# A change to a kernel

A Trainium2 kernel in raw Bass. Each change is traced through the code before it is run; then its result is given, and at the end why.

## The inputs

From the reference program:

~~~python
kernel_name = 'mk_conv_preact_d2_conv_nhwc128_r2_2c2d84'
~~~

The reference program's inputs, by name, type and shape:

~~~text
x: float32 [1, 256, 256, 64]
L0_conv_mask: float32 [1, 256, 256]
L0_conv_ln_in_w: float32 [64]
L0_conv_ln_in_b: float32 [64]
L0_conv_w_ap: float32 [64, 64]
L0_conv_b_ap: float32 [64]
L0_conv_w_ag: float32 [64, 64]
L0_conv_b_ag: float32 [64]
L0_conv_w_bp: float32 [64, 64]
L0_conv_b_bp: float32 [64]
L0_conv_w_bg: float32 [64, 64]
L0_conv_b_bg: float32 [64]
L0_conv_w_g: float32 [64, 64]
L0_conv_b_g: float32 [64]
L0_conv_w_z: float32 [64, 64]
L0_conv_b_z: float32 [64]
L0_conv_ln_out_w: float32 [64]
L0_conv_ln_out_b: float32 [64]
L1_conv_alpha_in: float32 [1]
L1_conv_beta_in: float32 [1]
L1_conv_W_la: float32 [64, 64]
L1_conv_b_la: float32 [64]
L1_conv_W_ga: float32 [64, 64]
L1_conv_b_ga: float32 [64]
L1_conv_W_lb: float32 [64, 64]
L1_conv_b_lb: float32 [64]
L1_conv_W_gb: float32 [64, 64]
L1_conv_b_gb: float32 [64]
L1_conv_alpha_o: float32 [1]
L1_conv_beta_o: float32 [1]
L1_conv_W_go: float32 [64, 64]
L1_conv_b_go: float32 [64]
L1_conv_W_lo: float32 [64, 64]
L1_conv_b_lo: float32 [64]
~~~

## The kernel

This version passes the check below. Parts that the changes do not touch are left out, as marked.

~~~python
import numpy as np
from contextlib import ExitStack
import concourse.bass as bass
from concourse import mybir
ROWS = 256
COLS = 256
CH = 64
P = 128
ROW = 2 * CH
GR = 4
NG = ROWS // GR
BANK = 512
CHUNK = 16
NQ = CH // CHUNK
LOAD_ROWS = 16
LOAD_SLOTS = 4
LG = LOAD_ROWS // GR
BR = 32
BG = BR // GR
NB = ROWS // BR
HR = 16
HG = HR // GR
HS = 4
AHEAD = 4
SPREAD_LAG = 5
TG = 16
NT = NG // TG
QW = 4 * 2 * CHUNK
W_G = NQ * QW
W_Z = W_G + ROW
W_N = W_Z + ROW
EPS = 1e-5
SEL = 32 * 2 + 2 + 2 * (TG - 1) + 30
C_ID, C_GM, C_ONES, C_E0, C_NE0, C_N = 0, 128, 256, 384, 385, 386
L_CM, L_DROP, L_SEL, L_ECOL, L_BSEL, L_N = 0, 128, 256, 384, 512, 640
V_LNW, V_LNB, V_OW, V_OB, V_AI, V_BI, V_AO, V_BO, V_N = range(9)
def build(nc, x, mask, w0, w1, bias0, bias1, vecs, consts, norm_consts, spread, ones3, out):
    f32 = mybir.dt.float32
    bf16 = mybir.dt.bfloat16
    ALU = mybir.AluOpType
    ACT = mybir.ActivationFunctionType
    ds = bass.ds
    x_tok = x[0].rearrange("r (p q) c -> p r (q c)", q=2)
    out_tok = out[0].rearrange("r (p q) c -> p r (q c)", q=2)
    p_dram = nc.dram_tensor("p_scratch", [P, CH // 2, 2 * ROWS * 2], f32, kind="Internal").ap()
    p_blocks = p_dram.rearrange("p c (q r e) -> p (c q) (r e)", q=2, e=2)
    x1_dram = nc.dram_tensor("x1_scratch", [P, ROWS, ROW], f32, kind="Internal").ap()
    ctx = ExitStack()
    with ctx:
        def sb(name, cols, dt=f32):
            return ctx.enter_context(nc.sbuf_tensor(name, [P, cols], dt))
        def sem(name):
            return ctx.enter_context(nc.semaphore(name))
        XT = ctx.enter_context(nc.sbuf_tensor("XT", [P, ROWS, P], f32))
        AB = sb("AB", 2 * 2 * CHUNK * ROWS)
        CF = sb("CF", C_N)
        RAW = sb("RAW", W_N)
        EFF = sb("EFF", W_N)
        BROW = sb("BROW", ROW, bf16)
        ONES3 = sb("ONES3", P, bf16)
        MS = sb("MS", 2 * BANK)
        S1 = sb("S1", BANK)
        WK = sb("WK", 7 * BANK)
        REC = sb("REC", 6 * NG)
        rows_tmp = sb("rows_tmp", 2 * ROWS // 4)
        VEC = sb("VEC", V_N)
        T = sb("T", 24)
        PS = ctx.enter_context(nc.psum_tensor("PS", [P, 8, BANK], f32))
        ident = CF[:, C_ID:C_ID + P]
        group_mean = CF[:, C_GM:C_GM + P]
        ones = CF[:, C_ONES:C_ONES + P]
        bias_all = RAW[:, 0:W_Z]
# ... lines 73 to 75 left out
        def part(n):
            nonlocal at
            at += n
            return AB[:, at - n:at]
        NCF = part(L_N)
# ... lines 81 to 91 left out
        ab = AB[:, :].rearrange("p (q k r) -> p q k r", q=2, r=ROWS)
        ptb = AB[:, 0:2 * CH * BR * 2].rearrange("p (s m n) -> p s m n", s=2, n=2 * BR)
        xb = AB[:, 2 * CH * BR * 2:4 * CH * BR * 2].rearrange("p (s r m) -> p s r m", s=HS, m=ROW)
# ... lines 95 to 97 left out
        biased = [WK[:, 0:BANK], WK[:, BANK:2 * BANK], WK[:, 6 * BANK:7 * BANK], S1[:, :]]
        pn = WK[:, 0:2 * BANK].rearrange("p (s r m) -> p s r m", s=2, m=ROW)
        pt = WK[:, 2 * BANK:4 * BANK].rearrange("p (s n) -> p s n", s=2)
        sg = [WK[:, 4 * BANK:5 * BANK], WK[:, 5 * BANK:6 * BANK], MS[:, 0:BANK], MS[:, BANK:2 * BANK]]
# ... lines 102 to 136 left out
        proj_done = [sem(f"proj_done{layer}") for layer in range(2)]
        sig_done = sem("sig_done")
        msk_done = sem("msk_done")
        bias_added = sem("bias_added")
        gate_bias_added = sem("gate_bias_added")
        prod_done = [sem(f"prod_done{layer}") for layer in range(2)]
        ein_done = sem("ein_done")
# ... lines 144 to 147 left out
        p_in = [sem(f"p_in{s}") for s in range(2)]
        xb_in = [sem(f"xb_in{s}") for s in range(HS)]
        xb_stored = [sem(f"xb_stored{s}") for s in range(HS)]
        pn_done = sem("pn_done")
        tb_done = sem("tb_done")
        pt_ready = sem("pt_ready")
        g_done = sem("g_done")
        sg_done = sem("sg_done")
        z_done = sem("z_done")
        y_done = sem("y_done")
        xadd_done = sem("xadd_done")
        x1tr_done = sem("x1tr_done")
        x1t_ready = sem("x1t_ready")
        N_CONSTS = 6
        block = ctx.enter_context(nc.Block())
        def rounds(eng, body, n, peeled, last=None):
            for i in range(peeled):
                body(i)
            with eng.Fori(peeled, n if last is None else n - 1) as i:
                body(i)
            if last is not None:
                last(n - 1)
        def reached(eng, semaphore, value):
            if not isinstance(value, int) or value > 0:
                eng.wait_ge(semaphore, value)
        @block.sync
        def _(sp):
            def load_x(row, s):
                for h in range(2):
                    sp.dma_start(xs[:, s, h * LOAD_ROWS // 2:(h + 1) * LOAD_ROWS // 2, :],
                                 x_tok[:, ds(row + h * LOAD_ROWS // 2, LOAD_ROWS // 2), :]).then_inc(xs_in[s], 16)
            sp.dma_start(CF[:, :], consts).then_inc(ident_in, 16)
            load_x(0 * LOAD_ROWS, 0)
# ... lines 181 to 184 left out
            load_x(3 * LOAD_ROWS, 3)
            with sp.Fori(1, ROWS // LOAD_ROWS // LOAD_SLOTS) as t4:
                for s in range(LOAD_SLOTS):
                    row = sp.snap(t4 * (LOAD_SLOTS * LOAD_ROWS) + s * LOAD_ROWS)
                    sp.wait_ge(tr_done, t4 * (LG * LOAD_SLOTS) + LG * (s + 1 - LOAD_SLOTS))
                    load_x(row, s)
            for dst, src in ((NCF, norm_consts), (VEC[:, :], vecs), (RAW[:, :], w0),
                             (brow0[0:2, :], bias0), (spread_sb, spread), (ONES3[:, :], ones3)):
                sp.dma_start(dst, src).then_inc(consts_in, 16)
            for layer in range(2):
                if layer == 0:
                    sp.wait_ge(small_out, 4)
                    sp.dma_start(RAW[:, :], w1).then_inc(raw1_in, 16)
                source, sink = (x_tok, x1_dram) if layer == 0 else (x1_dram, out_tok)
                def store_pair(q, pair):
                    at_pair = q * (CHUNK // 2) + pair
                    if not isinstance(q, int):
                        at_pair = sp.snap(at_pair)
                    sp.wait_ge(st_ready, q * CHUNK + (2 * pair + 2 + CH * layer))
                    sp.dma_start(p_dram[:, ds(at_pair, 1), :],
                                 st[:, pair % 2].rearrange("p n e -> p (n e)").unsqueeze(1)
                                 ).then_inc(p_stored[pair % 2], 16)
                def load_p(row, s, quarters):
                    for h in quarters:
                        sp.dma_start(ptb[:, s, h * CH // 4:(h + 1) * CH // 4, :],
                                     p_blocks[:, h * CH // 4:(h + 1) * CH // 4, ds(row * 2, 2 * BR)]
                                     ).then_inc(p_in[s], 16)
                def load_rows(row, s):
                    for h in range(2):
                        sp.dma_start(xb[:, s, h * HR // 2:(h + 1) * HR // 2, :],
                                     source[:, ds(row + h * HR // 2, HR // 2), :]).then_inc(xb_in[s], 16)
                def store_rows(row, s):
                    sp.dma_start(sink[:, ds(row, HR), :], xb[:, s]).then_inc(xb_stored[s], 16)
                with sp.Fori(0, NQ - 1) as q:
                    for pair in range(CHUNK // 2):
                        store_pair(q, pair)
                for pair in range(CHUNK // 2):
                    store_pair(NQ - 1, pair)
                    if pair == 1:
                        sp.wait_ge(ein_done, CH * layer + CH - CHUNK + 2 * pair + 2)
                        load_rows(0, 0)
                    if pair == 3:
                        sp.wait_ge(ein_done, CH * layer + CH - CHUNK + 2 * pair + 2)
                        for s in range(2):
                            sp.wait_ge(p_stored[s], 16 * (CH // 4 * layer + (CH - CHUNK) // 4))
                    if 3 <= pair < 6:
                        load_p(0, 0, (pair - 3,))
                for s in range(2):
                    sp.wait_ge(p_stored[s], 16 * (CH // 4) * (layer + 1))
                load_p(0, 0, (3,))
                load_rows(HR, 1)
                load_p(BR, 1, range(4))
                load_rows(2 * HR, 2)
                load_rows(3 * HR, 3)
                def block(b2, s, more):
                    for h in range(2):
                        slot = 2 * s + h
                        if isinstance(b2, int):
                            row = b2 * (2 * BR) + s * BR + h * HR
                            row_in, p_row = row + HS * HR, row + 2 * BR
                            groups = (row + HR) // GR + NG * layer
                            stores = 16 * (b2 + 1 + NB // 2 * layer)
                        else:
                            row = sp.snap(b2 * (2 * BR) + (s * BR + h * HR))
                            row_in = sp.snap(b2 * (2 * BR) + (s * BR + h * HR + HS * HR))
                            p_row = sp.snap(b2 * (2 * BR) + (s * BR + 2 * BR))
                            groups = sp.snap(b2 * (2 * BG) + ((s * BR + h * HR + HR) // GR + NG * layer))
                            tiles = sp.snap(b2 * (2 * BG) + ((s + 1) * BG + NG * layer))
                            stores = sp.snap(b2 * 16 + 16 * (1 + NB // 2 * layer))
                        sp.wait_ge(xadd_done, groups)
                        store_rows(row, slot)
                        if more:
                            if h == 0:
                                sp.wait_ge(tb_done, tiles)
                                load_p(p_row, s, range(4))
                            sp.wait_ge(xb_stored[slot], stores)
                            if layer == 0:
                                sp.wait_ge(x1tr_done, groups)
                            load_rows(row_in, slot)
                with sp.Fori(0, NB // 2 - 1) as b2:
                    for s in range(2):
                        block(b2, s, True)
                for s in range(2):
                    block(NB // 2 - 1, s, False)
                if layer == 0:
                    sp.wait_ge(xadd_done, NG)
                    sp.dma_start(brow1[0:2, :], bias1).then_inc(brow1_in, 16)
                for s in range(HS):
                    sp.wait_ge(xb_stored[s], 16 * (NB // 2) * (layer + 1))
        @block.tensor
        def _(pe):
            def mm(dst, lhsT, rhs, start=True, stop=True):
                return nc.tensor.matmul(dst, lhsT, rhs, start=start, stop=stop)
            pe.wait_ge(ident_in, 16)
            def transpose_loads(t4):
                for s in range(LOAD_SLOTS):
                    for u in range(LG):
                        g = s * LG + u
                        if u == 0:
                            pe.wait_ge(xs_in[s], t4 * 32 + 32)
                        reached(pe, xt_ready, t4 * (LG * LOAD_SLOTS) + (g - 3))
                        for r in range(GR):
                            last = nc.tensor.transpose(PS[:, g % 4, r * P:(r + 1) * P], xs[:, s, u * GR + r, :], ident)
                        last.then_inc(tr_done, 1)
            transpose_loads(0)
            pe.wait_ge(mask_in, 16)
            for q in range(2):
                for h in range(2):
                    src = maskn.rearrange("p (h c q) -> p h q c", h=2, q=2)[:, h, q]
                    last = nc.tensor.transpose(PS[:, 7, (2 * q + h) * P:(2 * q + h + 1) * P], src, ident)
            last.then_inc(mask_tr, 1)
            with pe.Fori(1, ROWS // LOAD_ROWS // LOAD_SLOTS) as t4:
                transpose_loads(t4)
            smalls = [0]
            def small(pairs):
                smalls[0] += 1
                pe.wait_ge(small_in, smalls[0])
                for args in pairs:
                    last = mm(*args)
                last.then_inc(small_out, 1)
            pe.wait_ge(mask_ready, 1)
            small([(PS[:, 7, 0:1], group_mean, T[:, 0:1])])
# ... lines 307 to 311 left out
            def fold_weights():
                small([(PS[:, 5, :], drop, wW[:, 0:BANK], True, False),
                       (PS[:, 5, :], lnb_col, RAW[:, 0:BANK], False, False),
                       (PS[:, 5, :], bsel, brow0[0:2, 0:BANK], False, True),
                       (PS[:, 6, 0:P], drop, wW[:, W_G:W_Z], True, False),
                       (PS[:, 6, 0:P], lnb_col, RAW[:, W_G:W_Z], False, False),
                       (PS[:, 6, 0:P], bsel, brow0[0:2, W_G:W_Z], False, True),
                       (PS[:, 6, P:2 * P], cm, wW[:, W_Z:W_N]),
                       (PS[:, 6, 2 * P:3 * P], lnb_all, RAW[:, W_Z:W_N], True, False),
                       (PS[:, 6, 2 * P:3 * P], ones[0:2, :], brow0[0:2, W_Z:W_N], False, True)])
            def spread_rstd(t, u):
                if u == 0:
                    pe.wait_ge(rb_ready, t + 1)
                reached(pe, zn_done, t * TG + max(u - 1, 0))
                mm(PS[:, 5 + u % 2, :], spread_sb[:, u * P:(u + 1) * P], parts3).then_inc(bc_done, 1)
# ... lines 327 to 349 left out
            for layer in range(2):
                free = sqp_ready if layer == 0 else st_ready
                def project(q, g):
                    bank = PS[:, g % 4, :]
                    n = q * NG + (g - 3)
                    if layer == 0:
                        reached(pe, prod_done[0], n)
                    else:
                        reached(pe, bias_added, n)
                    for r in range(GR):
                        last = mm(bank[:, r * QW:(r + 1) * QW], XT[:, g * GR + r, :], EFF[:, ds(q * QW, QW)])
                    last.then_inc(proj_done[layer], 1)
                def chunk(q):
                    for g in range(AHEAD, NG):
                        project(q, g)
                    for g in range(AHEAD):
                        project(q + 1, g)
                    pe.wait_ge(prod_done[layer], q * NG + NG)
                    for c in range(CHUNK):
                        reached(pe, free, q * CHUNK + (max(c - 3, 0) + CH * layer))
                        for jq in range(2):
                            for kq in range(2):
                                last = mm(PS[:, 4 + c % 4, jq * ROWS:(jq + 1) * ROWS],
                                          ab[:, kq, 2 * c + 1, jq::2], ab[:, kq, 2 * c, :], kq == 0, kq == 1)
                        last.then_inc(ein_done, 1)
                pe.wait_ge(folded, layer + 1)
                for g in range(AHEAD):
# ... lines 377 to 394 left out
                base = NG * layer
                pe.wait_ge(free, CH * (layer + 1) if layer == 1 else CH)
                for step in range(NG + 3):
                    g = step
                    if g < NG:
                        pe.wait_ge(pn_done, base + g + 1)
                        reached(pe, pt_ready, base + g - 1)
                        for r in range(GR):
                            last = nc.tensor.transpose(PS[:, 4 + g % 2, r * P:(r + 1) * P], pn[:, g % 2, r, :], ident)
                        last.then_inc(tb_done, 1)
                    if AHEAD <= g < NG:
                        pe.wait_ge(sg_done if layer == 0 else gate_bias_added, g - 1)
                        for r in range(GR):
                            last = mm(PS[:, g % 2, r * P:(r + 1) * P], XT[:, g * GR + r, :], EFF[:, W_G:W_Z])
                        last.then_inc(g_done, 1)
                    g = step - 1
                    if 0 <= g < NG:
                        pe.wait_ge(pt_ready, base + g + 1)
                        reached(pe, y_done, base + g - 1)
                        bank = PS[:, 6 + g % 2, :]
                        mm(bank, ONES3[:, :], BROW[:, :].unsqueeze(1).to_broadcast([P, GR, ROW]), True, False)
                        for r in range(GR):
                            last = mm(bank[:, r * P:(r + 1) * P], pt[:, g % 2, r * P:(r + 1) * P], w_out,
                                      False, r == GR - 1)
                        last.then_inc(z_done, 1)
                    g = step - 3
                    if layer == 0 and 0 <= g < NG:
                        pe.wait_ge(xadd_done, g + 1)
                        if g < 2:
                            pe.wait_ge(sg_done, g + 3)
                        reached(pe, x1t_ready, g - 1)
                        for r in range(GR):
                            row = g * GR + r
                            last = nc.tensor.transpose(PS[:, 2 + g % 2, r * P:(r + 1) * P],
                                                       xb[:, row // HR % HS, row % HR, :], ident)
                        last.then_inc(x1tr_done, 1)
                if layer == 0:
                    pe.wait_ge(x1t_ready, NG)
                    small([(PS[:, 7, 0:1], group_mean, T[:, 0:1])])
                    small([(PS[:, 7, 2:3], group_mean, T[:, 3:4])])
                    small([(PS[:, 7, 4:6], ones, T[:, 10:12])])
        @block.scalar
        def _(act):
            def transposed(t4):
                for g in range(LG * LOAD_SLOTS):
                    n = t4 * (LG * LOAD_SLOTS) + g
                    act.wait_ge(tr_done, n + 1)
                    nc.scalar.activation(XT[:, ds(n * GR, GR), :].rearrange("p r n -> p (r n)"), PS[:, g % 4, :],
                                         ACT.Copy).then_inc(xt_ready, 1)
            transposed(0)
# ... lines 445 to 448 left out
            def root(n, dst, src):
                act.wait_ge(var_ready, n)
                nc.scalar.activation(dst, src, ACT.Sqrt).then_inc(std_ready, 1)
            root(1, T[:, 5:6], T[:, 4:5])
            act.wait_ge(norm_ready, 1)
            def centred(t):
                for u in range(TG):
                    n = t * TG + u
                    act.wait_ge(mm1_done, n + 1)
                    nc.scalar.activation(XT[:, ds(n * GR, GR), :].rearrange("p r n -> p (r n)"), PS[:, u % 4, :],
                                         ACT.Identity, bias=T[:, 15:16], scale=CF[:, C_NE0:C_NE0 + 1]
                                         ).then_inc(zc_done, 1)
                    reached(act, mm2_done, n - 1)
                    nc.scalar.activation(sq[:, u % 2], PS[:, u % 4, :], ACT.Square, bias=T[:, 14:15]
                                         ).then_inc(sq_ready, 1)
                root(t + 2, sd[0:96, :], ve[0:96, :])
# ... lines 465 to 467 left out
            for layer in range(2):
                base = NQ * NG * layer
                def gates(q, g4):
                    for u in range(4):
                        n = q * NG + (g4 * 4 + u)
                        if layer == 0:
                            act.wait_ge(proj_done[0], n + 1)
                            reached(act, prod_done[0], n - 3)
                            nc.scalar.activation(
                                sig[:, u], PS[:, u, :].rearrange("p (t k) -> p t k", k=4 * CHUNK)[:, :, 0:2 * CHUNK],
                                ACT.Sigmoid).then_inc(sig_done, 1)
                        else:
                            act.wait_ge(bias_added, n + 1)
                            tile = biased[u].rearrange("p (t k) -> p t k", k=4 * CHUNK)[:, :, 0:2 * CHUNK]
                            nc.scalar.activation(tile, tile, ACT.Sigmoid).then_inc(sig_done, 1)
                def chunk(q, last=False):
                    with act.Fori(1, NG // 4) as g4:
                        gates(q, g4)
                    if not last:
                        gates(q + 1, 0)
                    for c in range(CHUNK):
                        s = (c // 2) % 2
                        act.wait_ge(ein_done, q * CHUNK + (c + 1 + CH * layer))
                        if c % 2 == 0:
                            reached(act, p_stored[s], q * (16 * CHUNK // 4) + 16 * (c // 4 + CH // 4 * layer))
# ... lines 493 to 507 left out
                def finish_steps(g0, n_steps, lo):
                    for k in range(n_steps):
                        g = g0 + k
                        if lo[0] <= k < lo[1]:
                            act.wait_ge(tb_done, g + (1 + base))
                            reached(act, z_done, g + (base - 1))
                            if layer == 1:
                                nc.scalar.activation(pt[:, k % 2], PS[:, 4 + k % 2, :], ACT.Identity,
                                                     bias=T[:, 8:9], scale=T[:, 6:7]).then_inc(pt_ready, 1)
                            else:
                                nc.scalar.activation(pt[:, k % 2], PS[:, 4 + k % 2, :], ACT.Copy
                                                     ).then_inc(pt_ready, 1)
                                ahead = isinstance(g, int) and g < AHEAD
                                if ahead:
                                    act.wait_ge(proj_done[0], NQ * NG + g + 1)
                                else:
                                    act.wait_ge(g_done, g - (AHEAD - 1))
                                reached(act, xadd_done, g - 3)
                                nc.scalar.activation(sg[k % 4], PS[:, k if ahead else k % 2, :], ACT.Sigmoid
                                                     ).then_inc(sg_done, 1)
                        if layer == 1 and lo[2] <= k < lo[3]:
                            act.wait_ge(gate_bias_added, g)
                            tile = sg[(k - 1) % 4]
                            nc.scalar.activation(tile, tile, ACT.Sigmoid).then_inc(sg_done, 1)
                        if layer == 0 and lo[2] <= k < lo[3]:
                            h = g - 4
                            act.wait_ge(x1tr_done, h + 1)
                            nc.scalar.activation(XT[:, ds(h * GR, GR), :].rearrange("p r n -> p (r n)"),
                                                 PS[:, 2 + k % 2, :], ACT.Copy).then_inc(x1t_ready, 1)
# ... lines 537 to 541 left out
                if layer == 0:
                    root(NT + 3, T[:, 5:6], T[:, 4:5])
                    root(NT + 4, T[:, 17:18], T[:, 16:17])
        @block.gpsimd
        def _(pool):
            pool.wait_ge(mask_ready, 1)
            with pool.Fori(0, NQ) as q:
                with pool.Fori(0, NG // 4) as g4:
                    for u in range(4):
                        pool.wait_ge(sig_done, q * NG + (g4 * 4 + (u + 1)))
                        rows = maskT[:, :, ds(g4 * (4 * GR) + u * GR, GR)].rearrange("p q r -> p r q")
                        tile = sig[:, u].rearrange("p (r q) k -> p r q k", q=2)
                        nc.gpsimd.tensor_tensor(tile, tile, rows.unsqueeze(3).to_broadcast([P, GR, 2, 2 * CHUNK]),
                                                ALU.mult).then_inc(msk_done, 1)
            for layer in range(2):
                if layer == 1:
                    def products(q, g4):
                        for u in range(4):
                            n = q * NG + (g4 * 4 + u)
                            pool.wait_ge(sig_done, n + (1 + NQ * NG))
                            v = biased[u].rearrange("p (r q k) -> p q k r", q=2, k=4 * CHUNK)
                            nc.gpsimd.tensor_tensor(ab[:, :, :, ds(g4 * (4 * GR) + u * GR, GR)], v[:, :, 2 * CHUNK:4 * CHUNK, :],
                                                    v[:, :, 0:2 * CHUNK, :], ALU.mult).then_inc(prod_done[1], 1)
                    for s in range(HS):
                        pool.wait_ge(xb_stored[s], 16 * (NB // 2))
                    with pool.Fori(0, NQ) as q:
                        pool.wait_ge(ein_done, q * CHUNK + CH)
                        products(q, 0)
                        with pool.Fori(1, NG // 4) as g4:
                            products(q, g4)
                base = NG * layer
                with pool.Fori(0, NB // 2) as b2:
                    for s in range(HS):
                        pool.wait_ge(xb_in[s], b2 * 32 + 32 * (1 + NB // 2 * layer))
                        for u in range(HG):
                            g = s * HG + u
                            pool.wait_ge(y_done, b2 * (2 * BG) + (g + 1 + base))
                            rows = xb[:, s, u * GR:(u + 1) * GR, :].rearrange("p r m -> p (r m)")
                            nc.gpsimd.tensor_tensor(rows, rows, sg[g % 4], ALU.add).then_inc(xadd_done, 1)
        @block.vector
        def _(dve):
            steps = [0]
            counts = {"small": 0}
            def step(ins):
                steps[0] += 1
                ins.then_inc(dve_step, 1)
                dve.wait_ge(dve_step, steps[0])
            def answer():
                counts["small"] += 1
                dve.wait_ge(small_out, counts["small"])
            def col(i):
                return T[:, i:i + 1]
            V = nc.vector
            def final(ins, semaphore, value):
                ins.then_inc(semaphore, 1)
                dve.wait_ge(semaphore, value)
            def rsqrt(dst, var, std, n, tmp_):
                dve.wait_ge(std_ready, n)
                step(V.reciprocal(dst, std))
                step(V.scalar_tensor_tensor(tmp_, dst, -0.5, dst, ALU.mult, ALU.mult))
                step(V.tensor_tensor(tmp_, tmp_, var, ALU.mult))
                return V.scalar_tensor_tensor(dst, tmp_, 1.5, dst, ALU.add, ALU.mult)
            def group_norm(n):
                V.bn_aggr(T[:, 0:2], REC[:, :]).then_inc(small_in, 1)
                answer()
                step(V.tensor_copy(col(2), PS[:, 7, 0:1]))
                step(V.tensor_tensor(col(7), col(0), col(2), ALU.subtract))
                V.scalar_tensor_tensor(col(3), col(7), col(7), col(1), ALU.mult, ALU.add).then_inc(small_in, 1)
                answer()
                V.tensor_scalar(col(4), PS[:, 7, 2:3], EPS, None, ALU.add).then_inc(var_ready, 1)
                step(rsqrt(col(6), col(4), col(5), n, col(7)))
                step(V.scalar_tensor_tensor(col(8), col(2), -1.0, col(6), ALU.mult, ALU.mult))
            def split3(dst, src, done):
                step(V.tensor_copy(dst[0:1, :], src[0:1, :]))
                step(V.tensor_copy(spare_bf, src))
                step(V.tensor_tensor(spare, src, spare_bf, ALU.subtract))
                step(V.tensor_copy(dst[32:33, :], spare[32:33, :]))
                step(V.tensor_copy(spare_bf, spare))
                step(V.tensor_tensor(spare, spare, spare_bf, ALU.subtract))
                done(V.tensor_copy(dst[64:65, :], spare[64:65, :]))
# ... lines 622 to 625 left out
            def record(t4):
                for g in range(LG * LOAD_SLOTS):
                    n = t4 * (LG * LOAD_SLOTS) + g
                    dve.wait_ge(xt_ready, n + 1)
                    V.bn_stats(REC[:, ds(n * 6, 6)], XT[:, ds(n * GR, GR), :].rearrange("p r n -> p (r n)")
                               ).then_inc(bn_done, 1)
# ... lines 632 to 649 left out
            def normalise(t):
                dve.wait_ge(mm2_done, t * TG + TG)
                V.tensor_scalar(ve[0:96, :], PS[0:96, 4, :], EPS, None, ALU.add).then_inc(var_ready, 1)
                dve.wait_ge(std_ready, t + 2)
                r, w = rt[0:96, :], tmp[0:96, :]
# ... lines 655 to 666 left out
                for u in range(TG):
                    n = t * TG + u
                    dve.wait_ge(bc_done, n + 1)
                    tile = XT[:, ds(n * GR, GR), :].rearrange("p r n -> p (r n)")
                    V.tensor_tensor(tile, tile, PS[:, 5 + u % 2, :], ALU.mult).then_inc(zn_done, 1)
            CHAIN = 10
            made = [0]
            def chain(t, ins):
                made[0] += 1
                ins.then_inc(dve_chain, 1)
                dve.wait_ge(dve_chain, t * CHAIN + made[0])
            def normalise_round(t):
                made[0] = 0
                normalise(t)
                assert made[0] == CHAIN
            rounds(dve, normalise_round, NT, 1)
            for layer in range(2):
                def products(q, g4):
                    for u in range(4):
                        n = q * NG + (g4 * 4 + u)
                        dve.wait_ge(msk_done, n + 1)
                        v = PS[:, u, :].rearrange("p (r q k) -> p q k r", q=2, k=4 * CHUNK)
                        w = sig[:, u].rearrange("p (r q) k -> p q k r", q=2)
                        V.tensor_tensor(ab[:, :, :, ds(g4 * (4 * GR) + u * GR, GR)], v[:, :, 2 * CHUNK:4 * CHUNK, :],
                                        w, ALU.mult).then_inc(prod_done[0], 1)
                def add_biases(q, g4):
                    for u in range(4):
                        n = q * NG + (g4 * 4 + u)
                        dve.wait_ge(proj_done[1], n + 1)
                        reached(dve, prod_done[1], n - 3)
                        bias = bias_all[:, ds(q * QW, QW)].unsqueeze(1).to_broadcast([P, GR, QW])
                        V.tensor_tensor(biased[u].rearrange("p (r m) -> p r m", m=QW),
                                        PS[:, u, :].rearrange("p (r m) -> p r m", m=QW), bias, ALU.add
                                        ).then_inc(bias_added, 1)
                def chunk(q, last=False):
                    if layer == 0:
                        with dve.Fori(0, NG // 4) as g4:
# ... lines 704 to 709 left out
                    for c in range(CHUNK):
                        s = (c // 2) % 2
                        dve.wait_ge(st_ready, q * CHUNK + (c + 1 + CH * layer))
                        if layer == 0:
                            reached(dve, acc_done, q * CHUNK + c)
                            V.tensor_tensor(S1[:, :], S1[:, :], st[:, s, :, c % 2], ALU.add).then_inc(s1_done, 1)
                            dve.wait_ge(sqp_ready, q * CHUNK + (c + 1))
                            dve.wait_ge(s1_done, q * CHUNK + (c + 1))
                            V.tensor_tensor(S2, S2, sqp, ALU.add).then_inc(acc_done, 1)
                        else:
                            V.bn_stats(REC[:, ds((q * CHUNK + c) * 6, 6)], st[:, s, :, c % 2]).then_inc(acc_done, 1)
                if layer == 0:
                    rounds(dve, chunk, NQ, 1)
# ... lines 723 to 726 left out
                if layer == 0:
                    var = sqp
                    step(V.scalar_tensor_tensor(S1[:, :], S1[:, :], 1.0 / CH ** 2, S1[:, :], ALU.mult, ALU.mult))
                    step(V.scalar_tensor_tensor(var, S2, 1.0 / CH, S1[:, :], ALU.mult, ALU.subtract))
                    V.tensor_scalar(var, var, 0.0, EPS, ALU.max, ALU.add).then_inc(var_ready, 1)
                    dve.wait_ge(std_ready, NT + 2)
                    def rstd_rows(i):
                        def rows(tile):
                            return tile.rearrange("p (q r) -> p q r", q=2)[:, :, i * ROWS // 4:(i + 1) * ROWS // 4]
                        r, w = rows(S1[:, :]), rows_tmp[:, :].rearrange("p (q r) -> p q r", q=2)
                        step(V.reciprocal(r, r))
                        step(V.scalar_tensor_tensor(w, r, -0.5, r, ALU.mult, ALU.mult))
                        step(V.tensor_tensor(w, w, rows(var), ALU.mult))
                        return V.scalar_tensor_tensor(r, w, 1.5, r, ALU.add, ALU.mult)
                    final(rstd_rows(0), weights_ready, 1)
                else:
# ... lines 743 to 745 left out
                    step(V.tensor_tensor(col(7), col(0), col(2), ALU.subtract))
                    V.scalar_tensor_tensor(col(3), col(7), col(7), col(1), ALU.mult, ALU.add).then_inc(small_in, 1)
                    answer()
                    V.tensor_scalar(col(4), PS[:, 7, 2:3], 1.0 / P, EPS, ALU.mult, ALU.add).then_inc(var_ready, 1)
                    step(rsqrt(col(6), col(4), col(5), NT + 5, col(7)))
                    step(V.tensor_tensor(col(6), col(6), VEC[:, V_AO:V_AO + 1], ALU.mult))
# ... lines 752 to 756 left out
                def finish_steps(g0, n_steps, lo):
                    for k in range(n_steps):
                        g = g0 + k
                        if lo[0] <= k < lo[1]:
                            s, u = (k // BG) % 2, k % BG
                            if u == 0:
                                dve.wait_ge(p_in[s], g0 * 4 + 64 * (1 + NB // 2 * layer))
                            reached(dve, tb_done, g + (base - 1))
                            for q in range(2):
                                src = ptb[:, s].rearrange("p (c q) (r e) -> p q c r e", q=2, e=2)
                                dst = pn[:, k % 2].rearrange("p r (q c e) -> p q c r e", q=2, e=2)
                                tile = src[:, q, :, u * GR:(u + 1) * GR, :]
                                if layer == 0:
                                    rs = rstd2[:, q, ds(g * GR, GR)].unsqueeze(1).unsqueeze(3)
                                    ins = V.tensor_tensor(dst[:, q], tile, rs.to_broadcast([P, CH // 2, GR, 2]),
                                                          ALU.mult)
                                else:
                                    ins = V.tensor_copy(dst[:, q], tile)
                            ins.then_inc(pn_done, 1)
                            if layer == 0 and isinstance(g0, int) and g0 == 0 and k in (3, 6, 9):
                                step(rstd_rows(k // 3))
                        if layer == 1 and lo[4] <= k < lo[5]:
                            h = g - 1
                            ahead = isinstance(h, int) and h < AHEAD
                            if ahead:
                                dve.wait_ge(proj_done[1], NQ * NG + h + 1)
                            else:
                                dve.wait_ge(g_done, h + (1 + NG - 2 * AHEAD))
                            reached(dve, xadd_done, h + (base - 3))
                            bias = bias_all[:, W_G:W_Z].unsqueeze(1).to_broadcast([P, GR, ROW])
                            V.tensor_tensor(sg[(k - 1) % 4].rearrange("p (r m) -> p r m", m=ROW),
                                            PS[:, h if ahead else (k - 1) % 2, :].rearrange("p (r m) -> p r m", m=ROW),
                                            bias, ALU.add).then_inc(gate_bias_added, 1)
                        if lo[2] <= k < lo[3]:
                            h = g - 2
                            dve.wait_ge(z_done, h + (1 + base))
                            dve.wait_ge(sg_done, h + (1 + base))
                            tile = sg[(k + 2) % 4]
                            V.tensor_tensor(tile, PS[:, 6 + k % 2, :], tile, ALU.mult).then_inc(y_done, 1)
                        if layer == 0 and lo[4] <= k < lo[5]:
                            h = g - 5
                            dve.wait_ge(x1t_ready, h + 1)
                            V.bn_stats(REC[:, ds(h * 6, 6)], XT[:, ds(h * GR, GR), :].rearrange("p r n -> p (r n)")
                                       ).then_inc(bn_done, 1)
                third = 5 if layer == 0 else 1
                finish_steps(0, 16, (0, 16, 2, 16, third, 16))
                with dve.Fori(1, NG // 16) as i:
                    finish_steps(i * 16, 16, (0, 16, 0, 16, 0, 16))
                finish_steps(NG, 5, (0, 0, 0, 2, 0, third))
                if layer == 0:
                    dve.wait_ge(bn_done, 2 * NG)
                    dve.wait_ge(raw1_in, 16)
                    group_norm(NT + 3)
                    step(V.tensor_tensor(col(9), col(0), col(6), ALU.mult))
                    step(V.tensor_tensor(col(10), col(9), col(8), ALU.add))
                    step(V.tensor_tensor(col(11), col(6), col(6), ALU.mult))
                    step(V.tensor_tensor(col(11), col(11), col(1), ALU.mult))
                    V.scalar_tensor_tensor(col(11), col(10), col(10), col(11), ALU.mult, ALU.add).then_inc(small_in, 1)
                    answer()
                    step(V.tensor_scalar(T[:, 18:20], PS[:, 7, 4:6], 1.0 / P, None, ALU.mult))
                    step(V.scalar_tensor_tensor(col(7), col(18), col(18), col(19), ALU.mult, ALU.subtract))
                    V.tensor_scalar(col(16), col(7), -1.0, EPS, ALU.mult, ALU.add).then_inc(var_ready, 1)
                    step(rsqrt(col(13), col(16), col(17), NT + 4, col(7)))
                    step(V.tensor_tensor(col(13), col(13), VEC[:, V_AI:V_AI + 1], ALU.mult))
# ... lines 821 to 858 left out
def kernel(**inputs):
# ... lines 860 to 863 left out
    def weights(gate_a, gate_b, lin_a, lin_b, gate_o, lin_o):
        four = np.stack([gate_a, gate_b, lin_a, lin_b], 1).reshape(CH, 2, 2, NQ, CHUNK)
        four = four.transpose(0, 3, 1, 4, 2).reshape(CH, NQ, CH)
        cols = np.concatenate([four, gate_o[:, None], lin_o[:, None]], 1)
        gap = np.zeros_like(cols)
        even = np.stack([cols, gap], 2).reshape(CH, W_N)
        odd = np.stack([gap, cols], 2).reshape(CH, W_N)
        return np.ascontiguousarray(np.concatenate([even, odd], 0))
    def biases(gate_a, gate_b, lin_a, lin_b, gate_o, lin_o):
        four = np.stack([gate_a, gate_b, lin_a, lin_b], 0).reshape(2, 2, NQ, CHUNK)
        cols = np.concatenate([four.transpose(2, 0, 3, 1).reshape(NQ, CH), gate_o[None], lin_o[None]], 0)
        gap = np.zeros_like(cols)
        return np.stack([np.stack([cols, gap], 1).reshape(W_N), np.stack([gap, cols], 1).reshape(W_N)], 0)
# ... lines 877 to 898 left out
    args = [nc.dram_tensor(n, v.shape, mybir.dt.from_np(v.dtype), kind="ExternalInput").ap()
            for n, v in arrays.items()]
    out = nc.dram_tensor("out", (1, ROWS, COLS, CH), mybir.dt.float32, kind="ExternalOutput").ap()
# ... lines 902 to 905 left out
~~~

## The check

Each version is built for the chip and then run in the instruction-level simulator with its race detector on. The run must end, and the outputs must be finite and agree with the reference within bounds. A version can fail by a data race, a semaphore race, a deadlock, NaN or inf, wrong values, a read of memory that it has not written, or a refusal by the build. The simulator fills memory that was never written with NaN and refuses most reads of bytes that still belong to an earlier tile.

## Change 1, to the kernel above

~~~diff
--- before.py
+++ after.py
@@ -44,7 +44,6 @@
     out_tok = out[0].rearrange("r (p q) c -> p r (q c)", q=2)
     p_dram = nc.dram_tensor("p_scratch", [P, CH // 2, 2 * ROWS * 2], f32, kind="Internal").ap()
     p_blocks = p_dram.rearrange("p c (q r e) -> p (c q) (r e)", q=2, e=2)
-    x1_dram = nc.dram_tensor("x1_scratch", [P, ROWS, ROW], f32, kind="Internal").ap()
     ctx = ExitStack()
     with ctx:
         def sb(name, cols, dt=f32):
@@ -157,6 +156,7 @@
         y_done = sem("y_done")
         xadd_done = sem("xadd_done")
         x1tr_done = sem("x1tr_done")
+        x1back_done = sem("x1back_done")
         x1t_ready = sem("x1t_ready")
         N_CONSTS = 6
         block = ctx.enter_context(nc.Block())
@@ -195,7 +195,6 @@
                 if layer == 0:
                     sp.wait_ge(small_out, 4)
                     sp.dma_start(RAW[:, :], w1).then_inc(raw1_in, 16)
-                source, sink = (x_tok, x1_dram) if layer == 0 else (x1_dram, out_tok)
                 def store_pair(q, pair):
                     at_pair = q * (CHUNK // 2) + pair
                     if not isinstance(q, int):
@@ -212,15 +211,15 @@
                 def load_rows(row, s):
                     for h in range(2):
                         sp.dma_start(xb[:, s, h * HR // 2:(h + 1) * HR // 2, :],
-                                     source[:, ds(row + h * HR // 2, HR // 2), :]).then_inc(xb_in[s], 16)
+                                     x_tok[:, ds(row + h * HR // 2, HR // 2), :]).then_inc(xb_in[s], 16)
                 def store_rows(row, s):
-                    sp.dma_start(sink[:, ds(row, HR), :], xb[:, s]).then_inc(xb_stored[s], 16)
+                    sp.dma_start(out_tok[:, ds(row, HR), :], xb[:, s]).then_inc(xb_stored[s], 16)
                 with sp.Fori(0, NQ - 1) as q:
                     for pair in range(CHUNK // 2):
                         store_pair(q, pair)
                 for pair in range(CHUNK // 2):
                     store_pair(NQ - 1, pair)
-                    if pair == 1:
+                    if layer == 0 and pair == 1:
                         sp.wait_ge(ein_done, CH * layer + CH - CHUNK + 2 * pair + 2)
                         load_rows(0, 0)
                     if pair == 3:
@@ -232,45 +231,38 @@
                 for s in range(2):
                     sp.wait_ge(p_stored[s], 16 * (CH // 4) * (layer + 1))
                 load_p(0, 0, (3,))
-                load_rows(HR, 1)
+                if layer == 0:
+                    load_rows(HR, 1)
                 load_p(BR, 1, range(4))
-                load_rows(2 * HR, 2)
-                load_rows(3 * HR, 3)
-                def block(b2, s, more):
-                    for h in range(2):
-                        slot = 2 * s + h
-                        if isinstance(b2, int):
-                            row = b2 * (2 * BR) + s * BR + h * HR
-                            row_in, p_row = row + HS * HR, row + 2 * BR
-                            groups = (row + HR) // GR + NG * layer
-                            stores = 16 * (b2 + 1 + NB // 2 * layer)
-                        else:
-                            row = sp.snap(b2 * (2 * BR) + (s * BR + h * HR))
-                            row_in = sp.snap(b2 * (2 * BR) + (s * BR + h * HR + HS * HR))
+                if layer == 0:
+                    load_rows(2 * HR, 2)
+                    load_rows(3 * HR, 3)
+                with sp.Fori(0, NB // 2 - 1) as b2:
+                    for s in range(2):
+                        for h in range(2):
+                            slot = 2 * s + h
+                            row = sp.snap(b2 * (2 * BR) + (slot * HR + (HS * HR if layer == 0 else 0)))
                             p_row = sp.snap(b2 * (2 * BR) + (s * BR + 2 * BR))
-                            groups = sp.snap(b2 * (2 * BG) + ((s * BR + h * HR + HR) // GR + NG * layer))
+                            groups = sp.snap(b2 * (2 * BG) + ((slot + 1) * HG + NG * layer))
                             tiles = sp.snap(b2 * (2 * BG) + ((s + 1) * BG + NG * layer))
-                            stores = sp.snap(b2 * 16 + 16 * (1 + NB // 2 * layer))
-                        sp.wait_ge(xadd_done, groups)
-                        store_rows(row, slot)
-                        if more:
-                            if h == 0:
+                            if layer == 0:
+                                sp.wait_ge(x1tr_done, groups)
+                                load_rows(row, slot)
+                            else:
+                                sp.wait_ge(xadd_done, groups)
+                                store_rows(row, slot)
+                            if h == 1 - layer:
                                 sp.wait_ge(tb_done, tiles)
                                 load_p(p_row, s, range(4))
-                            sp.wait_ge(xb_stored[slot], stores)
-                            if layer == 0:
-                                sp.wait_ge(x1tr_done, groups)
-                            load_rows(row_in, slot)
-                with sp.Fori(0, NB // 2 - 1) as b2:
-                    for s in range(2):
-                        block(b2, s, True)
-                for s in range(2):
-                    block(NB // 2 - 1, s, False)
                 if layer == 0:
                     sp.wait_ge(xadd_done, NG)
                     sp.dma_start(brow1[0:2, :], bias1).then_inc(brow1_in, 16)
-                for s in range(HS):
-                    sp.wait_ge(xb_stored[s], 16 * (NB // 2) * (layer + 1))
+                else:
+                    for slot in range(HS):
+                        sp.wait_ge(xadd_done, 2 * NG - (HS - 1 - slot) * HG)
+                        store_rows(ROWS - (HS - slot) * HR, slot)
+                    for slot in range(HS):
+                        sp.wait_ge(xb_stored[slot], 16 * (NB // 2))
         @block.tensor
         def _(pe):
             def mm(dst, lhsT, rhs, start=True, stop=True):
@@ -428,6 +420,15 @@
                             last = nc.tensor.transpose(PS[:, 2 + g % 2, r * P:(r + 1) * P],
                                                        xb[:, row // HR % HS, row % HR, :], ident)
                         last.then_inc(x1tr_done, 1)
+                    g = step - 1
+                    if layer == 1 and 0 <= g < NG:
+                        if g < 2:
+                            pe.wait_ge(gate_bias_added, g + 3)
+                        else:
+                            pe.wait_ge(xadd_done, base + g - 1)
+                        for r in range(GR):
+                            last = nc.tensor.transpose(PS[:, 2 + g % 2, r * P:(r + 1) * P], XT[:, g * GR + r, :], ident)
+                        last.then_inc(x1back_done, 1)
                 if layer == 0:
                     pe.wait_ge(x1t_ready, NG)
                     small([(PS[:, 7, 0:1], group_mean, T[:, 0:1])])
@@ -553,31 +554,26 @@
                         tile = sig[:, u].rearrange("p (r q) k -> p r q k", q=2)
                         nc.gpsimd.tensor_tensor(tile, tile, rows.unsqueeze(3).to_broadcast([P, GR, 2, 2 * CHUNK]),
                                                 ALU.mult).then_inc(msk_done, 1)
-            for layer in range(2):
-                if layer == 1:
-                    def products(q, g4):
-                        for u in range(4):
-                            n = q * NG + (g4 * 4 + u)
-                            pool.wait_ge(sig_done, n + (1 + NQ * NG))
-                            v = biased[u].rearrange("p (r q k) -> p q k r", q=2, k=4 * CHUNK)
-                            nc.gpsimd.tensor_tensor(ab[:, :, :, ds(g4 * (4 * GR) + u * GR, GR)], v[:, :, 2 * CHUNK:4 * CHUNK, :],
-                                                    v[:, :, 0:2 * CHUNK, :], ALU.mult).then_inc(prod_done[1], 1)
-                    for s in range(HS):
-                        pool.wait_ge(xb_stored[s], 16 * (NB // 2))
-                    with pool.Fori(0, NQ) as q:
-                        pool.wait_ge(ein_done, q * CHUNK + CH)
-                        products(q, 0)
-                        with pool.Fori(1, NG // 4) as g4:
-                            products(q, g4)
-                base = NG * layer
-                with pool.Fori(0, NB // 2) as b2:
-                    for s in range(HS):
-                        pool.wait_ge(xb_in[s], b2 * 32 + 32 * (1 + NB // 2 * layer))
-                        for u in range(HG):
-                            g = s * HG + u
-                            pool.wait_ge(y_done, b2 * (2 * BG) + (g + 1 + base))
-                            rows = xb[:, s, u * GR:(u + 1) * GR, :].rearrange("p r m -> p (r m)")
-                            nc.gpsimd.tensor_tensor(rows, rows, sg[g % 4], ALU.add).then_inc(xadd_done, 1)
+            with pool.Fori(0, NB // 2) as b2:
+                for s in range(HS):
+                    pool.wait_ge(xb_in[s], b2 * 32 + 32)
+                    for u in range(HG):
+                        g = s * HG + u
+                        pool.wait_ge(y_done, b2 * (2 * BG) + (g + 1))
+                        rows = xb[:, s, u * GR:(u + 1) * GR, :].rearrange("p r m -> p (r m)")
+                        nc.gpsimd.tensor_tensor(rows, rows, sg[g % 4], ALU.add).then_inc(xadd_done, 1)
+            def products(q, g4):
+                for u in range(4):
+                    n = q * NG + (g4 * 4 + u)
+                    pool.wait_ge(sig_done, n + (1 + NQ * NG))
+                    v = biased[u].rearrange("p (r q k) -> p q k r", q=2, k=4 * CHUNK)
+                    nc.gpsimd.tensor_tensor(ab[:, :, :, ds(g4 * (4 * GR) + u * GR, GR)], v[:, :, 2 * CHUNK:4 * CHUNK, :],
+                                            v[:, :, 0:2 * CHUNK, :], ALU.mult).then_inc(prod_done[1], 1)
+            with pool.Fori(0, NQ) as q:
+                pool.wait_ge(ein_done, q * CHUNK + CH)
+                products(q, 0)
+                with pool.Fori(1, NG // 4) as g4:
+                    products(q, g4)
         @block.vector
         def _(dve):
             steps = [0]
@@ -793,6 +789,14 @@
                             dve.wait_ge(sg_done, h + (1 + base))
                             tile = sg[(k + 2) % 4]
                             V.tensor_tensor(tile, PS[:, 6 + k % 2, :], tile, ALU.mult).then_inc(y_done, 1)
+                            if layer == 1:
+                                if (k - 2) % HG == 0:
+                                    reached(dve, xb_stored[(k - 2) // HG % HS], g - 2 - (k - 2) % 16)
+                                dve.wait_ge(x1back_done, h + 1)
+                                dve.wait_ge(y_done, h + (1 + base))
+                                rows = xb[:, (k - 2) // HG % HS, (k - 2) % HG * GR:((k - 2) % HG + 1) * GR, :]
+                                V.tensor_tensor(rows.rearrange("p r m -> p (r m)"), PS[:, 2 + k % 2, :], tile, ALU.add
+                                                ).then_inc(xadd_done, 1)
                         if layer == 0 and lo[4] <= k < lo[5]:
                             h = g - 5
                             dve.wait_ge(x1t_ready, h + 1)
~~~

### Trace

1. The diff, hunk by hunk.
 - `x1_dram` is removed; a semaphore `x1back_done` is added.
 - SP: `load_rows` always reads `x_tok`, `store_rows` always writes `out_tok`; row loads are issued for layer 0 only. The block loop is rewritten: layer 0 waits `x1tr_done` and reloads a slot of `xb`; layer 1 waits `xadd_done` and stores it. The tail stores the last four slots in layer 1 only.
 - PE: in layer 1, at each step, four transposes of `XT[:, g * GR + r, :]` go into bank `2 + g % 2`, incrementing `x1back_done`.
 - Pool: the layer 1 residual add and the `xb_stored` waits go; the layer 0 add and the layer 1 `products` stay.
 - DVE: in layer 1, after the `y_done` product, waits on `xb_stored`, `x1back_done` and `y_done`, then an add into `xb` from PSUM bank `2 + k % 2` and `tile`, incrementing `xadd_done`.

2. SP in layer 0. Is a slot refilled before its readers finish? For b2=0, slot=0: row = 64, groups = 4. `sp.wait_ge(x1tr_done, groups)` waits for the transposes of groups 0 to 3, and each PE transpose itself waits `xadd_done, g + 1`, so both the Pool add and the PE read of slot 0 are over. For b2=2, slot=3: row = 128+48+64 = 240, groups = 32+16 = 48; last rows 240 to 255. The loads count 32 per slot per round, matching `b2 * 32 + 32`. This refill is ordered.

3. Could layer 0 starve on `load_p`? It moved to h == 1. For s=0, SP first needs `x1tr_done` 8, which PE reaches at step 10 (g = step - 3 = 7). Step 10 needs `pn` of group 10, from the second 32-row block, loaded before the loop. Block 2 is first needed at g=16. For s=1 SP needs `x1tr_done` 16, at step 18, which reads block 2, already issued. The later rounds shift by 16. No cycle there.

4. Pool's `products` lost `pool.wait_ge(xb_stored[s], ...)`. `ab` and `xb` both lie in `AB`. The write waits `sig_done, n + (1 + NQ * NG)`, which follows `bias_added`, then `proj_done[1]`; PE issues those projections after its layer 0 `x1tr` transposes, and the Trainium skill's TensorE page states that matmuls start and complete in program order. So PE's reads of `xb` are over. Pool's own adds were seen by PE through `xadd_done`; DVE's reads of `ptb` precede `add_biases` in DVE order, and its last ones are seen through `tb_done`, which the PE order chains from `pn_done`. The removed waits guarded stores that no longer happen in layer 0.

5. Who holds x1 in `XT`? ACT writes `XT` from bank `2 + k % 2` in layer 0 with `x1t_ready`; PE waits `x1t_ready, NG` before layer 1. The printed layer 1 lines only read `XT`. The transpose writes fp32 to PSUM with one-bank outputs, 4 × 128 columns. The data is right.

6. Slot indices of the DVE add. First call, k=2: slot 0, part 0, `xb_stored` target 2 - 2 - 0 = 0, so no wait. In the loop with i=1, k=2: target 18 - 2 - 0 = 16 for slot 0; k=6: 22 - 2 - 4 = 16 for slot 1. For k=0, (−2)//4 % 4 = 3 and (−2) % 4 = 2: slot 3, third group, belonging to h = 14. Tail k=1: slot 3, group 3, h = 63. The operands are one PSUM and one SBUF input, legal for DVE. Indices hold.

7. Bank 2 and 3 ownership in layer 1. Gate groups 2 and 3 were projected ahead into banks 2 and 3 and are read by DVE at `PS[:, h if ahead else (k - 1) % 2, :]`. The guard for the new transposes is `pe.wait_ge(gate_bias_added, g + 3)` for g = 0, 1: counts 3 and 4, that is h = 2 and h = 3 done. For g >= 2, `xadd_done >= 64 + g - 1` means the add of group g - 2 has read the bank. No bank conflict.

8. Does that count 3 arrive in time? DVE's layer 1 first call is `finish_steps(0, 16, (0, 16, 2, 16, third, 16))` with third = 1. By trip:
 - k=0: `pn` of group 0.
 - k=1: `pn` of 1; gate bias h=0; `gate_bias_added` = 1.
 - k=2: `pn` of 2; gate bias h=1; `gate_bias_added` = 2; then y for h=0; then the new `dve.wait_ge(x1back_done, h + 1)`, needing 1.
 - k=3: gate bias h=2 would raise `gate_bias_added` to 3.

9. PE's side: at step 1, after z for group 0, the new code has g = 0 and waits `gate_bias_added` ≥ 3 before the first increment of `x1back_done`. That is the only printed producer of `x1back_done`. So PE needs DVE's k=3, and DVE sits in k=2 waiting for PE's group 0.

10. Might the count be offset, so that 3 is met earlier? The printed increment sits under `layer == 1`, one per h. ACT waits `gate_bias_added, g` before the sigmoid of tile (k - 1) % 4, h = g - 1; PE waits `g - 1` before reusing the bank of group g - 2. Both fit a start from zero. No other printed line increments it; part of `chunk` and of the surrounding lines is left out, but an extra increment would break both of these uses.

11. Could DVE's trip 3 overtake the wait? DVE's stream is in order: a semaphore wait at k=2 holds the instructions behind it, and the gate bias of h=2 is issued only at k=3. ACT cannot help: it increments `sg_done` but not `gate_bias_added`. SP and Pool wait on `xadd_done` or are finished.

12. Remaining places. `xadd_done` is now raised by Pool to 64 and by DVE afterwards; DVE comes after layer 0 through `x1t_ready`, which PE chained from `xadd_done` 64, so no two writers are concurrent. SP's layer 1 tail waits 2·64 − (3−slot)·4, ending at 128: consistent if the adds ran.

13. Weighing: steps 2 to 7 and 12 close. Steps 8 to 11 give a cycle met on every schedule at the first layer 1 output group: DVE waits on `x1back_done` 1 at k=2, PE waits on `gate_bias_added` 3 that DVE adds at k=3. The forecast is a deadlock.

Verdict before the run: it deadlocks (chance of passing: 3 in 100).

### Result

The version deadlocked.

~~~text
DeadlockException: Deadlock detected!
simulate(): machine quiescent with 13 timeline(s) still parked — deadlock:
  Core 0: DVE waits for PE, PE waits for DVE.
  The program has branches, so an instruction said to be still to come may never run.
  Core 0: DVE is stuck at I-10342 (EventSemaphore, just before kernel.py:798): x1back_done (Sem166) is 0 and must be >= 1. PE I-4500 (Matmult, kernel.py:430) would add 1, but comes 3 instructions after I-4497, where PE is stuck; 63 more instructions would add to it.
  Core 0: PE is stuck at I-4497 (Matmult, kernel.py:430): gate_bias_added (Sem138) is 2 and must be >= 3. DVE I-10349 (TensorTensor, kernel.py:783) would add 1, but comes 5 instructions after I-10342, where DVE is stuck; 29 more instructions would add to it.
  Core 0: PL is stuck at I-10817 (EventSemaphore): barrier_Pool_Activation_PE_DVE_SP_gather (Sem96) is 0 and must be >= 4. SP I-10814 (Drain) would add 1, but comes 36 instructions after I-10864, where SP is stuck; 3 more instructions would add to it.
  Core 0: ACT is stuck at I-7624 (EventSemaphore, just before kernel.py:516): tb_done (Sem158) is 66 and must be >= 67. PE I-4506 (Matmult,
~~~

## Trying a fix

Trace steps 8, 9 and 11 found this fault. I-10342 is DVE's k=2 wait, with `x1back_done` 0 of 1; I-4497 is PE's g=0 wait, with `gate_bias_added` 2 of 3. A repair must read banks 2 and 3 before the first residual add. The message is cut at ACT.

~~~diff
--- before.py
+++ after.py
@@ -773,15 +773,18 @@
                                 step(rstd_rows(k // 3))
                         if layer == 1 and lo[4] <= k < lo[5]:
-                            h = g - 1
-                            ahead = isinstance(h, int) and h < AHEAD
+                            ahead = isinstance(g, int) and g <= AHEAD
+                            todo = [(g - 1, k - 1)]
                             if ahead:
-                                dve.wait_ge(proj_done[1], NQ * NG + h + 1)
-                            else:
-                                dve.wait_ge(g_done, h + (1 + NG - 2 * AHEAD))
-                            reached(dve, xadd_done, h + (base - 3))
-                            bias = bias_all[:, W_G:W_Z].unsqueeze(1).to_broadcast([P, GR, ROW])
-                            V.tensor_tensor(sg[(k - 1) % 4].rearrange("p (r m) -> p r m", m=ROW),
-                                            PS[:, h if ahead else (k - 1) % 2, :].rearrange("p (r m) -> p r m", m=ROW),
-                                            bias, ALU.add).then_inc(gate_bias_added, 1)
+                                todo = [(j, j) for j in range(AHEAD)] if g == 1 else []
+                            for h, j in todo:
+                                if ahead:
+                                    dve.wait_ge(proj_done[1], NQ * NG + h + 1)
+                                else:
+                                    dve.wait_ge(g_done, h + (1 + NG - 2 * AHEAD))
+                                reached(dve, xadd_done, h + (base - 3))
+                                bias = bias_all[:, W_G:W_Z].unsqueeze(1).to_broadcast([P, GR, ROW])
+                                V.tensor_tensor(sg[j % 4].rearrange("p (r m) -> p r m", m=ROW),
+                                                PS[:, h if ahead else j % 2, :].rearrange("p (r m) -> p r m", m=ROW),
+                                                bias, ALU.add).then_inc(gate_bias_added, 1)
                         if lo[2] <= k < lo[3]:
                             h = g - 2
~~~

DVE now adds all four opening gate biases at k=1, so counts 3 and 4 arrive before its first `x1back_done` wait. Their `xadd_done` targets, 61 to 64, come from layer 0. Later, DVE trip k needs PE step k - 1, which needs only adds up to group k - 4. The new risk is the earlier write of `sg[2]` and `sg[3]`. Left-out lines could still hide a race. Chance of passing: 83 in 100.

The patched version passed the check.

The run confirms that layer 1 gets past its first residual add without deadlock, race or wrong values; the patched version was not run on a chip. The patch cures the fault and gives up only the spread of opening biases 1 to 3 over trips k=2 to 4. "A repair must read banks 2 and 3" is too strong: group 0's guard needs only bank 2, and only group 1's guard needs bank 3. `sg[1]` is also written a trip earlier, which the new risk named above leaves out.

## Why change 1 failed

The deciding rule, from code and message: each engine's later instructions stay behind its unmet wait. The guard itself is needed. Before the change, only the opening gates of groups 2 and 3 used banks 2 and 3 in the printed layer 1 pass of this loop, and DVE waited there for no PE transpose of `XT`. A chip would hang too (not run): the Trainium skill's page on debugging hangs names an unsatisfiable set of semaphore waits as a cause.

The trace in hindsight. The forecast was right, for the right cause. Steps 8, 9 and 11 decided it, and they hold.

Step 10 is false in "before reusing the bank of group g - 2": for g = 4 and 5 the banks 0 and 1 were last used by groups 0 and 1, that is g - 4; g - 2 holds from g = 6. Its conclusion stands. Its doubt about unseen increments rested on left-out lines; the message's count settles it.

The patched version keeps the lines of steps 2 to 7 and 12, except that it rewrites the gate-bias read quoted in step 7 with the same banks, and the simulator found no fault there.

To carry over. When code gains a cross-engine round trip, set each engine's instructions side by side, a loop's first trips included, and check that no count the producer waits for is added only behind the consumer's new wait, directly or through another engine.
